# A change to a kernel

A Trainium2 kernel in raw Bass for eight cores. Each change is traced through the code before it is run; then its result is given, and at the end why.

## The inputs

From the reference program:

~~~python
kernel_name = 'mk_seq_postln_d1_jaxref_1024_9dcb24'
def setup_inputs(seed: int = 0):
    np.random.seed(seed)
    _w = jnp.asarray
    def _L0_attn_setup():
        import jax, jax.numpy as jnp
        import numpy as np
        B, S, D = (4, 2048, 1024)
        key = jax.random.key(seed)
        k1, k2 = jax.random.split(key)
        x = jax.random.normal(k1, (B, S, D), dtype=jnp.float32)
        W = jax.random.normal(k2, (2 * D, D), dtype=jnp.float32) * 0.02
        return {'x': x, 'W': W}
    _L0_attn_in = _L0_attn_setup()
    def _L0_ffn_setup():
        import jax, jax.numpy as jnp
        import numpy as np
        DIM = 1024
        def _reference_tuple_inner(x, W_r, W_k, W_v, mu_r, mu_k):
            B, T, C = x.shape
            x_prev = jnp.concatenate([jnp.zeros((B, 1, C), x.dtype), x[:, :-1, :]], axis=1)
            xr = mu_r * x + (1.0 - mu_r) * x_prev
            xk = mu_k * x + (1.0 - mu_k) * x_prev
            r = jax.nn.sigmoid(jnp.einsum('btc,dc->btd', xr, W_r))
            k = jnp.einsum('btc,dc->btd', xk, W_k)
            k_act = jnp.square(jax.nn.relu(k))
            out = r * jnp.einsum('btc,dc->btd', k_act, W_v)
            new_state = x[:, -1, :]
            return (out, new_state)
        key = jax.random.key(seed)
        ks = jax.random.split(key, 6)
        B, T, C = (8, 2048, DIM)
        x = jax.random.normal(ks[0], (B, T, C), dtype=jnp.float32)
        s = 1.0 / np.sqrt(C)
        W_r = jax.random.uniform(ks[1], (C, C), jnp.float32, -s, s)
        W_k = jax.random.uniform(ks[2], (C, C), jnp.float32, -s, s)
        W_v = jax.random.uniform(ks[3], (C, C), jnp.float32, -s, s)
        mu_r = jax.random.uniform(ks[4], (C,), jnp.float32)
        mu_k = jax.random.uniform(ks[5], (C,), jnp.float32)
        return {'x': x, 'W_r': W_r, 'W_k': W_k, 'W_v': W_v, 'mu_r': mu_r, 'mu_k': mu_k}
    _L0_ffn_in = _L0_ffn_setup()
    _d = {
        "L0_attn_x": _L0_attn_in["x"],
        "L0_attn_W": _L0_attn_in["W"],
        "L0_ffn_W_r": _L0_ffn_in["W_r"],
        "L0_ffn_W_k": _L0_ffn_in["W_k"],
        "L0_ffn_W_v": _L0_ffn_in["W_v"],
        "L0_ffn_mu_r": _L0_ffn_in["mu_r"],
        "L0_ffn_mu_k": _L0_ffn_in["mu_k"],
    }
    _x0 = _d["L0_attn_x"]
    _d["L0_attn_x"] = jax.random.normal(jax.random.fold_in(jax.random.key(seed), 1), (8, 2048, 1024), dtype=_x0.dtype)
    del _x0
    return _d
~~~

## The kernel

This version passes the check below. Lines that stand in the diff are not repeated here, as marked.

~~~python
import contextlib
import numpy as np
import concourse.bass as bass
import concourse.mybir as mybir
from concourse.bass_utils import run_bass_kernel_spmd
F32 = mybir.dt.float32
BF16 = mybir.dt.bfloat16
AF = mybir.ActivationFunctionType
ALU = mybir.AluOpType
AX = mybir.AxisListType
S, D = 2048, 1024
NCH = D // 128
NQ = S // 128
EPS = 1e-5
BASE = 16_416
KB = 1024
NST = 6
def build_program():
    nc = bass.Bass("TRN2", target_bir_lowering=False)
    def din(name, shape):
        return nc.dram_tensor(name, shape, F32, kind="ExternalInput").ap()
    x0_d = din("x0", [D, S])
    xtok_d = din("xtok", [S, D])
    wk_d, wv_d = din("wk", [D, D]), din("wv", [D, D])
    fr_d, fk_d, fv_d = din("fr", [D, D]), din("fk", [D, D]), din("fv", [D, D])
    mur_d, muk_d = din("mur", [128, NCH]), din("muk", [128, NCH])
    ident_d, mask_d = din("identm", [128, 128]), din("maskadd", [128, 128])
    y_d = nc.dram_tensor("y", [S, D], F32, kind="ExternalOutput").ap()
    x1_d = nc.dram_tensor("x1", [S, D], F32, kind="Internal").ap()
    x1t_d = nc.dram_tensor("x1t", [D, S], F32, kind="Internal").ap()
    def at(name, shape, dt, off):
        return nc.alloc_sbuf_tensor_at(name, shape, dt, offset=BASE + off, align_bytes=4).ap()
    def hilo(name, n, w, off):
        hi = at(name + "H", [128, n * w], BF16, off).rearrange("p (c w) -> p c w", w=w)
        lo = at(name + "L", [128, n * w], BF16, off + 2 * n * w).rearrange("p (c w) -> p c w", w=w)
        return hi, lo
    oA, oB, oC, oD, oE = 0, 32 * KB, 64 * KB, 96 * KB, 128 * KB
# ... lines 38 to 44 stand in the diff
    WK, WV = hilo("WK", 8, 1024, oD), hilo("WV", 8, 1024, oE)
    XP = [hilo("XP0", 8, 512, oF), hilo("XP1", 8, 512, oG), hilo("XP2", 8, 512, oF), hilo("XP3", 8, 512, oG)]
    XQ = [hilo("XQ0", 8, 512, oE + 16 * KB), hilo("XQ1", 8, 512, oG),
          hilo("XQ2", 8, 512, oE + 16 * KB), XP[3]]
    STG = [at(f"STG{i}", [128, 512], F32, oST + i * 2 * KB) for i in range(NST)]
# ... lines 50 to 62 stand in the diff
    IDN = at("IDN", [128, 128], F32, oM)
    MASK = at("MASK", [128, 128], F32, oM + 512)
    MUR = at("MUR", [128, NCH], F32, oM + 1024)
    MUK = at("MUK", [128, NCH], F32, oM + 1056)
    NEGM = at("NEGM", [128, 1], F32, oM + 1088)
    MX4 = at("MX4", [128, 4], F32, oM + 1104)
    Z4 = at("Z4", [128, 4], F32, oM + 1120)
    ZC = at("ZC", [128, 1], F32, oM + 1136)
    RZ = [at(f"RZ{i}", [128, 1], F32, oM + 1140 + 4 * i) for i in range(2)]
    BN = at("BN", [128, 12], F32, oM + 1152)
    MV = [at(f"MV{i}", [128, 2], F32, oM + 1200 + 8 * i) for i in range(2)]
    VE = [at(f"VE{i}", [128, 1], F32, oM + 1216 + 4 * i) for i in range(2)]
    RS = [at(f"RS{i}", [128, 1], F32, oM + 1224 + 4 * i) for i in range(2)]
    NEGH = at("NEGH", [128, 1], F32, oM + 1232)
    CONST0 = nc.alloc_sbuf_tensor_at("CONST0", [128, 1], F32, offset=BASE + oM + 1236, align_bytes=4)
    nc.const_aps.register(F32, 0.0, CONST0.ap())
    PS = [nc.alloc_psum_tensor(f"ps{i}", [128, 512], F32).ap() for i in range(8)]
    stack = contextlib.ExitStack()
    def sem(name):
        return stack.enter_context(nc.semaphore(name))
    ld_c = sem("ld_c")
    ld_st = [sem(f"ld_st{i}") for i in range(NST)]
    ld_z, st_x1, st_xt = ([sem(f"{n}{i}") for i in range(2)] for n in ("ld_z", "st_x1", "st_xt"))
    ld_xt = sem("ld_xt")
    ld_x1, st_y = ([sem(f"{n}{i}") for i in range(3)] for n in ("ld_x1", "st_y"))
    pe_p, pe_s, pe_t, pe_pv, pe_f = sem("pe_p"), sem("pe_s"), sem("pe_t"), sem("pe_pv"), sem("pe_f")
    v_step, v_st, v_p, v_pt = sem("v_step"), sem("v_st"), sem("v_p"), sem("v_pt")
    v_negm, v_z, v_var, v_x1 = sem("v_negm"), sem("v_z"), sem("v_var"), sem("v_x1")
    v_mx, v_mix, v_sq, v_ka = sem("v_mx"), sem("v_mix"), sem("v_sq"), sem("v_ka")
# ... lines 92 to 98 stand in the diff
        def ws(d, h, cc, w):
# ... lines 100 to 109 stand in the diff
            return xs((n - 32) // 8, cc, XP[(n - 32) // 8])
# ... lines 111 to 118 stand in the diff
    def G(q):
        return q // 4 + 1
    def first(q):
        return sum(G(p) for p in range(q + 1, NQ))
    def wid(q, g):
        return min(512, (q + 1) * 128 - g * 512)
    def t_p(q, g):
        return first(q) + 2 * max(0, NQ - 2 - q) + g
    def t_x(q, i):
        return (t_p(q - 1, 0) + G(q - 1) if q > 0 else 70) + i
# ... lines 129 to 137 stand in the diff
                sy.wait_ge(v_st, n - NST + 1)
            sy.dma_start(out=STG[n % NST], in_=chunk(n)[0]).then_inc(ld_st[n % NST], 16)
        for n in range(4):
            load(n)
        sy.dma_start(out=IDN, in_=ident_d).then_inc(ld_c, 16)
# ... lines 143 to 179 stand in the diff
            if n + 3 < 16:
                load_x1(n + 3)
        for i in range(3):
            sy.wait_ge(st_y[i], 16 * ((16 - i + 2) // 3))
    def gpsimd_program(gp):
        def load_z(q):
            gp.dma_start(out=Z[q % 2], in_=xtok_d[q * 128:(q + 1) * 128, :]).then_inc(ld_z[q % 2], 16)
# ... lines 187 to 192 stand in the diff
        load_z(14)
# ... lines 194 to 199 stand in the diff
                gp.wait_ge(a_xt, 2 * m + i + 1)
                dst = x1t_d[i * 512:(i + 1) * 512, q * 128:(q + 1) * 128].rearrange("(c p) s -> p c s", p=128)
                gp.dma_start(out=dst, in_=XTS[i].rearrange("p (c s) -> p c s", s=128)).then_inc(st_xt[i], 16)
# ... lines 203 to 226 stand in the diff
                        c = slice((4 * h + j) * 128, (4 * h + j + 1) * 128)
                        a = (WK[0][:, cc, c], WK[1][:, cc, c])
                        b = (x[0][:, cc, :], x[1][:, cc, :])
                    else:
                        a = tuple(y[:, cc, j * 128:(j + 1) * 128] for y in x)
                        b = tuple(y[:, cc, h * 512:(h + 1) * 512] for y in WV)
                    mm = triple(PS[(ss % 2) * 4 + j], a, b, cc == 0, cc == NCH - 1)
                    if cc == NCH - 1:
                        mm.then_inc(pe_p, 1)
        def scores(q):
            if q in (11, 7, 3):
                te.wait_ge(v_st, 72 + 8 * (2 - q // 4))
            x = XQ[q // 4]
            c = slice((q % 4) * 128, (q % 4 + 1) * 128)
            for g in range(G(q)):
                w = wid(q, g)
                if q < 15:
                    te.wait_ge(a_exp, first(q + 1) + g + 1)
                elif g < 3:
                    te.wait_ge(v_p, 60)
                else:
                    te.wait_ge(v_p, 64)
                for dc in range(NCH):
                    mm = triple(PS[g][:, 0:w], (x[0][:, dc, c], x[1][:, dc, c]),
                                (K[g][0][:, dc, 0:w], K[g][1][:, dc, 0:w]), dc == 0, dc == NCH - 1)
                mm.then_inc(pe_s, 1)
        def bank_free(e):
            if e < 2:
                te.wait_ge(v_p, 64)
            elif t_kind[e - 2][0] == "p":
                te.wait_ge(v_pt, t_kind[e - 2][1] + 1)
            else:
                te.wait_ge(a_xt, t_kind[e - 2][1] + 1)
        def flip_p(q, g):
            e = t_p(q, g)
            te.wait_ge(a_exp, first(q) + g + 1)
            bank_free(e)
            for j in range(wid(q, g) // 128):
                c = g * 512 + j * 128
                mm = te.transpose(PS[4 + e % 2][:, j * 128:(j + 1) * 128], PROB[:, c:c + 128], IDN)
            mm.then_inc(pe_t, 1)
        def flip_x(q, i):
            e = t_x(q, i)
            te.wait_ge(v_x1, NQ - q)
            bank_free(e)
            for j in range(4):
# ... lines 273 to 278 stand in the diff
            n = G(q)
            flip_p(q, 0)
            if n > 1:
# ... lines 282 to 287 stand in the diff
                if g == n - 1 and q < 15:
                    flip_x(q + 1, 0)
                if g == 0 and q < 15:
                    te.wait_ge(v_z, 15 - q)
                te.wait_ge(v_pt, first(q) + g + 1)
                pt = PT[(first(q) + g) % 2]
                nj = wid(q, g) // 128
                for j in range(nj):
                    ph, pl = pt[:, j * 128:(j + 1) * 128], pt[:, 512 + j * 128:512 + (j + 1) * 128]
                    vh, vl = V[g][0], V[g][1]
                    beg, end = g == 0 and j == 0, g == n - 1 and j == nj - 1
                    te.matmul(PS[6], ph, vh[:, j, 0:512], start=beg, stop=False)
                    te.matmul(PS[7], ph, vh[:, j, 512:1024], start=beg, stop=False)
                    te.matmul(PS[6], ph, vl[:, j, 0:512], start=False, stop=False)
                    te.matmul(PS[7], ph, vl[:, j, 512:1024], start=False, stop=False)
                    te.matmul(PS[6], pl, vh[:, j, 0:512], start=False, stop=end)
                    mm = te.matmul(PS[7], pl, vh[:, j, 512:1024], start=False, stop=end)
                    if j == nj - 1:
# ... lines 306 to 348 stand in the diff
        done = [0]
        def step(ins):
            ins.then_inc(v_step, 1)
            done[0] += 1
            ve.wait_ge(v_step, done[0])
        def minus(out, high, full):
            return ve.scalar_tensor_tensor(out, high, -1.0, full, op0=ALU.mult, op1=ALU.add)
        def low_st(a, b):
            for n in range(a, b):
                _, hi, lo = chunk(n)
                ve.wait_ge(a_st, n + 1)
                minus(lo, hi, STG[n % NST]).then_inc(v_st, 1)
        def low_p(ss):
            kind, h, tt = proj(ss)
            for j in range(4):
                ve.wait_ge(a_p, 4 * ss + j + 1)
                ps = PS[(ss % 2) * 4 + j]
                if kind == "K":
                    minus(K[tt][1][:, 4 * h + j, :], K[tt][0][:, 4 * h + j, :], ps).then_inc(v_p, 1)
                else:
                    c = slice(h * 512, (h + 1) * 512)
# ... lines 370 to 380 stand in the diff
        low_st(48, 56)
        for ss in range(4, 8):
            low_p(ss)
        low_st(56, 64)
        for ss in range(8, 16):
            low_p(ss)
        def row_max(q, g):
            w = wid(q, g)
            ve.wait_ge(pe_s, first(q) + g + 1)
            if g == G(q) - 1:
                d = PS[g][:, w - 128:w]
                step(ve.tensor_tensor(d, d, MASK, op=ALU.add))
            step(ve.reduce_max(MX4[:, g:g + 1], PS[g][:, 0:w], axis=AX.X))
        def neg_max(q):
            ve.reduce_max(NEGM, MX4[:, 0:G(q)], axis=AX.X, negate=True).then_inc(v_negm, 1)
        def low_p_t(q, g):
            k, w = first(q) + g, wid(q, g)
            ve.wait_ge(a_pt, k + 1)
            minus(PT[k % 2][:, 512:512 + w], PT[k % 2][:, 0:w],
                  PS[4 + t_p(q, g) % 2][:, 0:w]).then_inc(v_pt, 1)
        def inv_sum(q):
            ve.wait_ge(a_exp, first(q) + G(q))
            step(ve.reduce_sum(ZC, Z4[:, 0:G(q)], axis=AX.X))
            step(ve.tensor_scalar_mul(ZC, ZC, 2.0))
            step(ve.reciprocal(RZ[q % 2], ZC))
        def variance(m, src, eps):
            for h in range(2):
                st = ve.bn_stats(BN[:, 6 * h:6 * h + 6], src[:, h * 512:(h + 1) * 512])
            step(st)
            step(ve.bn_aggr(MV[m % 2], BN))
            ve.tensor_scalar_add(VE[m % 2], MV[m % 2][:, 1:2], eps).then_inc(v_var, 1)
        def normal(m, buf):
            ve.wait_ge(g_rs, m + 1)
            return ve.tensor_scalar(buf, buf, MV[m % 2][:, 0:1], RS[m % 2],
                                    op0=ALU.subtract, op1=ALU.mult)
        def attn_rows(q):
            ve.wait_ge(ld_z[q % 2], 16 * ((15 - q) // 2 + 1))
            ve.wait_ge(pe_pv, first(q) + G(q))
            z = Z[q % 2]
            ve.scalar_tensor_tensor(z[:, 0:512], PS[6], RZ[q % 2], z[:, 0:512],
                                    op0=ALU.mult, op1=ALU.add)
            ve.scalar_tensor_tensor(z[:, 512:1024], PS[7], RZ[q % 2], z[:, 512:1024],
                                    op0=ALU.mult, op1=ALU.add).then_inc(v_z, 1)
            ve.wait_ge(v_z, 16 - q)
# ... lines 425 to 442 stand in the diff
        neg_max(15)
        for q in range(15, -1, -1):
            low_p_t(q, 0)
            if G(q) > 1:
                low_p_t(q, 1)
            inv_sum(q)
            if q < 15:
                attn_rows(q + 1)
            if q > 0:
                row_max(q - 1, 0)
            if q < 15:
                normal(14 - q, Z[(q + 1) % 2]).then_inc(v_x1, 1)
            for g in range(1, G(q - 1) if q > 0 else 0):
                row_max(q - 1, g)
            if q > 0:
# ... lines 458 to 500 stand in the diff
                c = slice(h * 512, (h + 1) * 512)
# ... lines 502 to 508 stand in the diff
                step(ve.tensor_tensor(x1[:, c], x1[:, c], r, op=ALU.add))
                if h == 1:
                    variance(16 + n, x1, EPS)
# ... lines 512 to 522 stand in the diff
            for n in range(a, b):
                sc.wait_ge(ld_st[n % NST], 16 * (n // NST + 1))
                sc.copy(chunk(n)[1], STG[n % NST]).then_inc(a_st, 1)
        def high_p(ss):
            kind, h, tt = proj(ss)
            for j in range(4):
                sc.wait_ge(pe_p, 4 * ss + j + 1)
                ps = PS[(ss % 2) * 4 + j]
                if kind == "K":
# ... lines 532 to 542 stand in the diff
        high_st(48, 56)
        for ss in range(4, 8):
            high_p(ss)
        high_st(56, 64)
        for ss in range(8, 16):
            high_p(ss)
        def expo(q, g):
            w = wid(q, g)
            if g == 0:
                sc.wait_ge(v_negm, 16 - q)
            if q < 15:
                sc.wait_ge(pe_t, t_p(q + 1, g) + 1)
            sc.activation(out=PROB[:, g * 512:g * 512 + w], in_=PS[g][:, 0:w], func=AF.Exp,
                          bias=NEGM, scale=1.0, accum_out=Z4[:, g:g + 1]).then_inc(a_exp, 1)
        def high_p_t(q, g):
            k, w = first(q) + g, wid(q, g)
            sc.wait_ge(pe_t, t_p(q, g) + 1)
            if k >= 2:
                sc.wait_ge(pe_pv, k - 1)
            sc.copy(PT[k % 2][:, 0:w], PS[4 + t_p(q, g) % 2][:, 0:w]).then_inc(a_pt, 1)
        def rows_t(q):
            for i in range(2):
                sc.wait_ge(pe_t, t_x(q, i) + 1)
                if q < 15:
                    sc.wait_ge(st_xt[i], 16 * (15 - q))
                sc.copy(XTS[i], PS[4 + t_x(q, i) % 2]).then_inc(a_xt, 1)
# ... lines 569 to 575 stand in the diff
        for q in range(15, -1, -1):
            high_p_t(q, 0)
            if G(q) > 1:
                high_p_t(q, 1)
            for g in range(2):
                if q > 0 and g < G(q - 1):
                    expo(q - 1, g)
            for g in range(2, G(q)):
# ... lines 584 to 635 stand in the diff
        blk.tensor(tensor_program)
        blk.vector(vector_program)
        blk.scalar(scalar_program)
    stack.close()
    return nc
_NC_CACHE = []
def kernel(L0_attn_x, L0_attn_W, L0_ffn_W_r, L0_ffn_W_k, L0_ffn_W_v, L0_ffn_mu_r, L0_ffn_mu_k):
    x = np.asarray(L0_attn_x, dtype=np.float32)
    wat = np.asarray(L0_attn_W, np.float32)
    def flip(w):
        return np.ascontiguousarray(np.asarray(w, np.float32).T)
    def cols(m):
        return np.ascontiguousarray(np.asarray(m, np.float32).reshape(NCH, 128).T)
    mask = np.where(np.arange(128)[None, :] <= np.arange(128)[:, None], np.float32(0.0), np.float32(-1e30))
    if not _NC_CACHE:
        _NC_CACHE.append(build_program())
    nc = _NC_CACHE[0]
    shared = {"wk": flip(wat[:D]), "wv": flip(wat[D:]), "fr": flip(L0_ffn_W_r), "fk": flip(L0_ffn_W_k),
              "fv": flip(L0_ffn_W_v), "mur": cols(L0_ffn_mu_r), "muk": cols(L0_ffn_mu_k),
              "identm": np.eye(128, dtype=np.float32), "maskadd": mask.astype(np.float32)}
    in_maps = [dict(shared, x0=flip(x[b]), xtok=np.ascontiguousarray(x[b])) for b in range(8)]
    res = run_bass_kernel_spmd(nc, in_maps, core_ids=list(range(8)))
    return np.stack([np.asarray(r["y"]) for r in res.results], axis=0).astype(np.float32)
~~~

## The check

Each version is built for the chip and then run in the instruction-level simulator with its race detector on. The run must end, and the outputs must be finite and agree with the reference within bounds. A version can fail by a data race, a semaphore race, a deadlock, NaN or inf, wrong values, a read of memory that it has not written, or a refusal by the build. The simulator fills memory that was never written with NaN and refuses most reads of bytes that still belong to an earlier tile.

## Change 1, to the kernel above

~~~diff
--- before.py
+++ after.py
@@ -38,7 +38,8 @@
     oF = 160 * KB
     oG = oF + 16 * KB + 32
     oST = oG + 16 * KB
-    oM = oST + NST * 2 * KB
+    oX = oST + NST * 2 * KB
+    oM = oX + 2 * KB
     K = [hilo("K0", 8, 512, oA), hilo("K1", 8, 512, oB), hilo("K2", 8, 512, oC), hilo("K3", 8, 512, oE)]
     V = [hilo("V0", 4, 1024, oA + 16 * KB), hilo("V1", 4, 1024, oB + 16 * KB),
          hilo("V2", 4, 1024, oC + 16 * KB), hilo("V3", 4, 1024, oF)]
@@ -50,13 +51,13 @@
     PROB = at("PROB", [128, 2048], F32, oD)
     PT = [at(f"PT{i}", [128, 1024], BF16, oD + 8 * KB + i * 2 * KB) for i in range(2)]
     Z = [at(f"Z{i}", [128, 1024], F32, oD + 12 * KB + i * 4 * KB) for i in range(2)]
-    XTS = [at(f"XTS{i}", [128, 512], F32, oD + 20 * KB + i * 2 * KB) for i in range(2)]
-    MA = [at(f"MA{i}", [128, 512], F32, oD + 24 * KB + i * 2 * KB) for i in range(3)]
-    FR, FK, FV = hilo("FR", 8, 1024, oC), hilo("FK", 8, 1024, oB), hilo("FV", 8, 1024, oA)
-    XR, XK = hilo("XR", 8, 512, oE), hilo("XK", 8, 512, oG)
+    XTS = [at(f"XTS{i}", [128, 512], F32, oD + 24 * KB + i * 2 * KB) for i in range(2)]
+    MA = [at(f"MA{i}", [128, 512], F32, o) for i, o in enumerate((oD + 20 * KB, oD + 22 * KB, oX))]
+    FK, FR, FV = hilo("FK", 8, 1024, oC), hilo("FR", 8, 1024, oB), hilo("FV", 8, 1024, oA)
+    XK, XR = hilo("XK", 8, 512, oE), hilo("XR", 8, 512, oE + 16 * KB)
     X1T = at("X1T", [128, 8 * 513], F32, oF).rearrange("p (c w) -> p c w", w=513)
-    KA = hilo("KA", 8, 512, oD)
-    R = at("R", [128, 4 * 1024], F32, oE + 16 * KB).rearrange("p (c w) -> p c w", w=1024)
+    KA = hilo("KA", 8, 512, oG)
+    R = at("R", [128, 4 * 1024], F32, oD).rearrange("p (c w) -> p c w", w=1024)
     X1 = [at(f"X1_{i}", [128, 1024], F32, oD + 16 * KB + i * 4 * KB) for i in range(3)]
     KT = [at(f"KT{i}", [128, 512], F32, oD + 28 * KB + i * 2 * KB) for i in range(2)]
     MB = [at(f"MB{i}", [128, 512], F32, oST + i * 2 * KB) for i in range(3)]
@@ -92,7 +93,7 @@
     v_v, v_y, v_init = sem("v_v"), sem("v_y"), sem("v_init")
     a_st, a_p, a_pt, a_exp = sem("a_st"), sem("a_p"), sem("a_pt"), sem("a_exp")
     a_xt, a_mh, a_r, a_k, a_kh = sem("a_xt"), sem("a_mh"), sem("a_r"), sem("a_k"), sem("a_kh")
-    g_rs = sem("g_rs")
+    g_rs, g_d = sem("g_rs"), sem("g_d")
     def chunk(n):
         def xs(tt, cc, x):
             return x0_d[cc * 128:(cc + 1) * 128, tt * 512:(tt + 1) * 512], x[0][:, cc, :], x[1][:, cc, :]
@@ -100,10 +101,8 @@
             c = slice(h * 512, (h + 1) * 512)
             return d[cc * 128:(cc + 1) * 128, c], w[0][:, cc, c], w[1][:, cc, c]
         cc = n % 8
-        if n < 16:
-            return xs(0, n // 2, XP[0]) if n % 2 == 0 else ws(wk_d, 0, n // 2, WK)
         if n < 24:
-            return ws(wk_d, 1, cc, WK)
+            return xs(0, n // 3, XP[0]) if n % 3 == 0 else ws(wk_d, n % 3 - 1, n // 3, WK)
         if n < 40:
             return ws(wv_d, (n - 24) // 8, cc, WV)
         if n < 64:
@@ -111,8 +110,12 @@
         if n < 88:
             return xs(10 - n // 8, cc, XQ[10 - n // 8])
         w = (n - 88) // 16
-        return ws((fr_d, fk_d, fv_d)[w], (n - 88) // 8 % 2, cc, (FR, FK, FV)[w])
-    N_WR, N_WK, N_WV = 88, 104, 120
+        return ws((fk_d, fr_d, fv_d)[w], (n - 88) // 8 % 2, cc, (FK, FR, FV)[w])
+    N_WK, N_WR, N_WV, N_ALL = 88, 104, 120, 136
+    CASTS = {15: (64, 68), 14: (68, 72), 12: (72, 76), 11: (76, 80), 8: (80, 84), 7: (84, 88),
+             6: (88, 92), 5: (92, 96), 4: (96, 100), 3: (100, 104), 2: (104, 108), 1: (108, 112)}
+    MIXES = {9: (0, 3), 8: (3, 6), 7: (6, 8), 1: (8, 10), 0: (10, 13)}
+    TILES = {3: (0, 1), 2: (1, 2), 1: (2, 4), 0: (4, 6)}
     def proj(ss):
         tt, j = ss // 4, ss % 4
         return ("V" if (j >= 2) != (tt == 3) else "K"), j % 2, tt
@@ -129,9 +132,13 @@
     t_kind = {t_p(q, g): ("p", first(q) + g) for q in range(NQ) for g in range(G(q))}
     t_kind.update({t_x(q, i): ("x", 2 * (NQ - 1 - q) + i) for q in range(NQ) for i in range(2)})
     def mix_dst(n):
-        return (XR if n // 8 % 2 == 0 else XK), n % 8, (MUR if n // 8 % 2 == 0 else MUK)
+        return (XK if n // 8 % 2 == 0 else XR), n % 8, (MUK if n // 8 % 2 == 0 else MUR)
     def mtmp(n):
-        return MA if n < 16 else MB
+        return (MA if n < 24 else MB)[n % 3]
+    def bank(g):
+        return 1 + g % 3 if g < 8 else (3, 0, 6, 7, 1, 2, 4, 5)[g % 8]
+    def gate_tile(j):
+        return j % 4, j // 4
     def sync_program(sy):
         def load(n):
             if n >= NST:
@@ -143,37 +150,41 @@
         sy.dma_start(out=MASK, in_=mask_d).then_inc(ld_c, 16)
         sy.dma_start(out=MUR, in_=mur_d).then_inc(ld_c, 16)
         sy.dma_start(out=MUK, in_=muk_d).then_inc(ld_c, 16)
-        for n in range(4, 80):
+        for n in range(4, 86):
             load(n)
         def load_x1t(i):
             tt = 3 - i
             src = x1t_d.rearrange("(c p) s -> p c s", p=128)
+            for h in range(2):
+                sy.wait_ge(st_xt[h], 16 * min(16, 17 - 4 * tt))
             if tt > 0:
                 sy.dma_start(out=X1T, in_=src[:, :, tt * 512 - 1:(tt + 1) * 512]).then_inc(ld_xt, 16)
             else:
                 sy.dma_start(out=X1T[:, :, 1:513], in_=src[:, :, 0:512]).then_inc(ld_xt, 16)
         sy.wait_ge(pe_pv, first(12) + 4)
-        sy.wait_ge(st_xt[0], 16 * 5)
-        sy.wait_ge(st_xt[1], 16 * 5)
         load_x1t(0)
-        for n in range(80, 136):
+        for n in range(86, N_WV):
+            load(n)
+        sy.wait_ge(v_mix, 16)
+        load_x1t(1)
+        for n in range(N_WV, N_ALL):
             load(n)
         def load_x1(n):
             if n >= 3:
                 sy.wait_ge(st_y[n % 3], 16 * (n // 3))
             t = (3 - n // 4) * 4 + n % 4
             sy.dma_start(out=X1[n % 3], in_=x1_d[t * 128:(t + 1) * 128, :]).then_inc(ld_x1[n % 3], 16)
-        sy.wait_ge(v_mix, 16)
+        sy.wait_ge(v_mix, 24)
         for i in range(2):
             sy.wait_ge(st_x1[i], 16 * 8)
             sy.wait_ge(st_xt[i], 16 * 16)
         for n in range(3):
             load_x1(n)
         for n in range(16):
-            if n % 4 == 0 and n < 12:
-                i = n // 4 + 1
-                sy.wait_ge(v_mix, 16 * i)
-                load_x1t(i)
+            if n % 4 == 0 and 0 < n < 12:
+                i = n // 4
+                sy.wait_ge(v_mix, 16 * i + 16)
+                load_x1t(i + 1)
             t = (3 - n // 4) * 4 + n % 4
             sy.wait_ge(v_y, n + 1)
             sy.dma_start(out=y_d[t * 128:(t + 1) * 128, :], in_=X1[n % 3]).then_inc(st_y[n % 3], 16)
@@ -187,6 +198,15 @@
         def rstd(m):
             gp.wait_ge(v_var, m + 1)
             gp.tensor_tensor(RS[m % 2], VE[m % 2], NEGH, op=ALU.pow).then_inc(g_rs, 1)
+        def change(n):
+            cc = n % 8
+            if n % 16 == 0:
+                gp.wait_ge(ld_xt, 16 * (n // 16 + 1))
+            if n == 24:
+                gp.wait_ge(v_st, N_ALL)
+            if n >= 3:
+                gp.wait_ge(v_mix, n - 2)
+            gp.tensor_tensor(mtmp(n), X1T[:, cc, 1:513], X1T[:, cc, 0:512], op=ALU.subtract).then_inc(g_d, 1)
         gp.wait_ge(v_init, 1)
         gp.wait_ge(pe_p, 64)
         load_z(15)
@@ -194,6 +214,8 @@
         for q in range(15, -1, -1):
             m = 15 - q
             rstd(m)
+            if q == 0:
+                change(15)
             gp.wait_ge(v_x1, m + 1)
             gp.dma_start(out=x1_d[q * 128:(q + 1) * 128, :], in_=Z[q % 2]).then_inc(st_x1[q % 2], 16)
             for i in range(2):
@@ -203,24 +225,50 @@
             if q >= 2:
                 gp.wait_ge(st_x1[q % 2], 16 * (m // 2 + 1))
                 load_z(q - 2)
-        for n in range(16):
-            rstd(16 + n)
+            if q - 1 in MIXES:
+                for n in range(*MIXES[q - 1]):
+                    change(n)
+            if q == 1:
+                change(13)
+                change(14)
+        for i in range(4):
+            if i < 3:
+                if i == 2:
+                    gp.wait_ge(v_mix, 48)
+                    gp.memset(X1T[:, :, 0:1], 0.0)
+                for j in range(8):
+                    change(16 * (i + 1) + j)
+            for j in range(8):
+                if i < 3:
+                    change(16 * (i + 1) + 8 + j)
+                if j % 2 == 1:
+                    rstd(16 + 4 * i + j // 2)
     def tensor_program(te):
         def triple(out, a, b, at_first, at_last):
             te.matmul(out, a[0], b[0], start=at_first, stop=False)
             te.matmul(out, a[0], b[1], start=False, stop=False)
             return te.matmul(out, a[1], b[0], start=False, stop=at_last)
-        for ss in range(16):
+        def key_tile(j, cc, tt):
+            c = slice(j * 128, (j + 1) * 128)
+            return triple(PS[j], (WK[0][:, cc, c], WK[1][:, cc, c]),
+                          (XP[tt][0][:, cc, :], XP[tt][1][:, cc, :]), cc == 0, cc == NCH - 1)
+        for cc in range(NCH):
+            te.wait_ge(v_st, 3 * cc + 2)
+            for j in range(8):
+                if j == 4:
+                    te.wait_ge(v_st, 3 * cc + 3)
+                mm = key_tile(j, cc, 0)
+                if cc == NCH - 1:
+                    mm.then_inc(pe_p, 1)
+        for ss in range(2, 16):
             kind, h, tt = proj(ss)
             for cc in range(NCH):
-                if ss == 0:
-                    te.wait_ge(v_st, 2 * cc + 2)
-                elif ss < 4:
+                if ss < 4:
                     te.wait_ge(v_st, 8 + 8 * ss + cc + 1)
                 elif ss % 4 == 0:
                     te.wait_ge(v_st, 32 + 8 * tt + cc + 1)
                 for j in range(4):
-                    if cc == 0 and ss >= 2:
+                    if cc == 0:
                         te.wait_ge(v_p, 4 * (ss - 2) + j + 1)
                     x = XP[tt]
                     if kind == "K":
@@ -273,6 +321,53 @@
                 c = i * 512 + j * 128
                 mm = te.transpose(PS[4 + e % 2][:, j * 128:(j + 1) * 128], Z[q % 2][:, c:c + 128], IDN)
             mm.then_inc(pe_t, 1)
+        def ffn_tile(g):
+            i, j = g // 24, g % 24
+            ps = PS[bank(g)]
+            if j == 0:
+                te.wait_ge(v_mix, 16 * i + 8)
+                te.wait_ge(v_st, N_WK + 8)
+            elif j == 4:
+                te.wait_ge(v_st, N_WK + 16)
+            elif j == 8:
+                te.wait_ge(v_mix, 16 * i + 16)
+                te.wait_ge(v_st, N_WR + 8)
+            elif j == 12:
+                te.wait_ge(v_st, N_WR + 16)
+            elif j == 16:
+                te.wait_ge(v_ka, 8 * i + 8)
+                te.wait_ge(v_st, N_ALL)
+            if g < 3:
+                te.wait_ge(a_exp, first(4) + 2)
+            elif g < 9:
+                te.wait_ge(a_k, g - 2)
+            elif g == 9:
+                te.wait_ge(a_exp, 40)
+            elif g < 12:
+                te.wait_ge(v_z, 16)
+            elif g < 14:
+                te.wait_ge(a_k, g - 5)
+            elif g < 16:
+                te.wait_ge(a_xt, 32)
+            elif j < 8:
+                te.wait_ge(v_v, 8 * (i - 1) + j + 1)
+            elif j < 16:
+                te.wait_ge(a_k, 8 * i + j - 8 + 1)
+            else:
+                te.wait_ge(a_r, 8 * i + j - 16 + 1)
+            for cc in range(NCH):
+                if j < 8:
+                    a = tuple(y[:, cc, j * 128:(j + 1) * 128] for y in FK)
+                    b = tuple(y[:, cc, :] for y in XK)
+                elif j < 16:
+                    tc, h = gate_tile(j - 8)
+                    a = tuple(y[:, cc, tc * 128:(tc + 1) * 128] for y in XR)
+                    b = tuple(y[:, cc, h * 512:(h + 1) * 512] for y in FR)
+                else:
+                    a = tuple(y[:, cc, (j // 2 - 8) * 128:(j // 2 - 7) * 128] for y in KA)
+                    b = tuple(y[:, cc, (j % 2) * 512:(j % 2 + 1) * 512] for y in FV)
+                mm = triple(ps, a, b, cc == 0, cc == NCH - 1)
+            mm.then_inc(pe_f, 1)
         te.wait_ge(ld_c, 64)
         scores(15)
         for q in range(15, -1, -1):
@@ -282,6 +377,9 @@
                 flip_p(q, 1)
             if q > 0:
                 scores(q - 1)
+            if q in TILES:
+                for g in range(*TILES[q]):
+                    ffn_tile(g)
             for g in range(n):
                 if 1 <= g < n - 1:
                     flip_p(q, g + 1)
@@ -306,43 +404,9 @@
                         mm.then_inc(pe_pv, 1)
                     if g == n - 1 and j == 0 and q < 15:
                         flip_x(q + 1, 1)
-        for g in range(96):
-            i, j = g // 24, g % 24
-            ps = PS[g % 8]
-            if j == 0:
-                te.wait_ge(v_mix, 16 * i + 8)
-                te.wait_ge(v_st, N_WK)
-            elif j == 8:
-                te.wait_ge(v_mix, 16 * i + 16)
-                te.wait_ge(v_st, N_WV)
-            elif j == 16:
-                te.wait_ge(v_ka, 8 * i + 8)
-                te.wait_ge(v_st, N_WV + 16)
-            if g < 4:
-                te.wait_ge(a_exp, 40)
-            elif g < 6:
-                te.wait_ge(a_xt, 32)
-            elif g < 8:
-                te.wait_ge(v_z, 16)
-            elif j < 8:
-                te.wait_ge(v_v, 8 * (i - 1) + j + 1)
-            elif j < 16:
-                te.wait_ge(a_r, 8 * i + j - 8 + 1)
-            else:
-                te.wait_ge(a_k, 8 * i + j - 16 + 1)
-            for cc in range(NCH):
-                if j < 8:
-                    a = tuple(y[:, cc, (j // 2) * 128:(j // 2 + 1) * 128] for y in XR)
-                    b = tuple(y[:, cc, (j % 2) * 512:(j % 2 + 1) * 512] for y in FR)
-                elif j < 16:
-                    a = tuple(y[:, cc, (j - 8) * 128:(j - 7) * 128] for y in FK)
-                    b = tuple(y[:, cc, :] for y in XK)
-                else:
-                    a = tuple(y[:, cc, (j // 2 - 8) * 128:(j // 2 - 7) * 128] for y in KA)
-                    b = tuple(y[:, cc, (j % 2) * 512:(j % 2 + 1) * 512] for y in FV)
-                mm = triple(ps, a, b, cc == 0, cc == NCH - 1)
-            mm.then_inc(pe_f, 1)
-            if g == 1:
+        for g in range(6, 96):
+            ffn_tile(g)
+            if g == 8:
                 flip_x(0, 0)
                 flip_x(0, 1)
     def vector_program(ve):
@@ -370,11 +434,10 @@
                     minus(V[tt][1][:, j, c], V[tt][0][:, j, c], ps).then_inc(v_p, 1)
         ve.memset(NEGH, -0.5)
         ve.memset(CONST0.ap(), 0.0).then_inc(v_init, 1)
-        low_st(0, 24)
+        low_st(0, 34)
         low_p(0)
-        low_st(24, 32)
         low_p(1)
-        low_st(32, 40)
+        low_st(34, 40)
         low_p(2)
         low_st(40, 48)
         low_p(3)
@@ -425,18 +488,24 @@
             variance(15 - q, z, EPS / 4)
         def mix(n):
             _, cc, mu = mix_dst(n)
-            t = mtmp(n)
-            if n % 8 == 0 and n // 8 % 2 == 0:
-                ve.wait_ge(ld_xt, 16 * (n // 16 + 1))
-            if n > 0:
-                ve.wait_ge(v_mx, n)
-            step(ve.tensor_tensor(t[0], X1T[:, cc, 1:513], X1T[:, cc, 0:512], op=ALU.subtract))
-            ve.scalar_tensor_tensor(t[1 + n % 2], t[0], mu[:, cc:cc + 1], X1T[:, cc, 0:512],
+            ve.wait_ge(g_d, n + 1)
+            ve.scalar_tensor_tensor(mtmp(n), mtmp(n), mu[:, cc:cc + 1], X1T[:, cc, 0:512],
                                     op0=ALU.mult, op1=ALU.add).then_inc(v_mx, 1)
         def low_mix(n):
             dst, cc, _ = mix_dst(n)
             ve.wait_ge(a_mh, n + 1)
-            minus(dst[1][:, cc, :], dst[0][:, cc, :], mtmp(n)[1 + n % 2]).then_inc(v_mix, 1)
+            minus(dst[1][:, cc, :], dst[0][:, cc, :], mtmp(n)).then_inc(v_mix, 1)
+        def mixes(a, b):
+            for n in range(a, b):
+                mix(n)
+                if n > a:
+                    low_mix(n - 1)
+            low_mix(b - 1)
+        def key_rows(k):
+            ve.wait_ge(a_k, k + 1)
+            ve.tensor_tensor(KT[k % 2], KT[k % 2], KT[k % 2], op=ALU.mult).then_inc(v_sq, 1)
+            ve.wait_ge(a_kh, k + 1)
+            minus(KA[1][:, k % 8, :], KA[0][:, k % 8, :], KT[k % 2]).then_inc(v_ka, 1)
         ve.wait_ge(ld_c, 64)
         for g in range(4):
             row_max(15, g)
@@ -458,43 +527,35 @@
                 neg_max(q - 1)
             for g in range(2, G(q)):
                 low_p_t(q, g)
-            if q in (15, 14):
-                low_st(64 + 4 * (15 - q), 68 + 4 * (15 - q))
-            elif q in (11, 10):
-                low_st(72 + 4 * (11 - q), 76 + 4 * (11 - q))
-            elif q in (8, 7):
-                low_st(80 + 4 * (8 - q), 84 + 4 * (8 - q))
-                n0 = 4 * (8 - q)
-                mix(n0)
-                for n in range(n0 + 1, n0 + 4):
-                    mix(n)
-                    low_mix(n - 1)
-                low_mix(n0 + 3)
-            elif q in (6, 5):
-                low_st(N_WR + 8 * (6 - q), N_WR + 8 + 8 * (6 - q))
+            if q in CASTS:
+                low_st(*CASTS[q])
+            if q in TILES:
+                for k in range(*TILES[q]):
+                    key_rows(k)
+            if q in MIXES:
+                mixes(*MIXES[q])
         attn_rows(0)
+        mixes(13, 15)
+        key_rows(6)
         normal(15, Z[0]).then_inc(v_x1, 1)
+        mixes(15, 16)
+        key_rows(7)
         for i in range(4):
             for j in range(8):
+                if i > 0:
+                    if j == 0:
+                        n = 4 * i - 1
+                        normal(16 + n, X1[n % 3]).then_inc(v_y, 1)
+                    key_rows(8 * i + j)
+            for j in range(8):
                 if i == 0:
-                    low_st(N_WK + 2 * j, N_WK + 2 * j + 2)
-                elif j == 0:
-                    n = 4 * i - 1
-                    normal(16 + n, X1[n % 3]).then_inc(v_y, 1)
-                mix(16 * i + 8 + j)
-                if j > 0:
-                    low_mix(16 * i + 8 + j - 1)
-            low_mix(16 * i + 15)
-            for j in range(8):
-                k = 8 * i + j
-                if i == 0:
-                    low_st(N_WV + 2 * j, N_WV + 2 * j + 2)
-                ve.wait_ge(a_k, k + 1)
-                ve.tensor_tensor(KT[k % 2], KT[k % 2], KT[k % 2], op=ALU.mult).then_inc(v_sq, 1)
-                ve.wait_ge(a_kh, k + 1)
-                minus(KA[1][:, j, :], KA[0][:, j, :], KT[k % 2]).then_inc(v_ka, 1)
-            if i == 2:
-                ve.memset(X1T[:, :, 0:1], 0.0)
+                    low_st(N_WR + 8 + 3 * j, N_WR + 8 + 3 * j + 3)
+                if i < 3:
+                    mix(16 * (i + 1) + j)
+                    if j > 0:
+                        low_mix(16 * (i + 1) + j - 1)
+            if i < 3:
+                low_mix(16 * (i + 1) + 7)
             for j in range(8):
                 tc, h = j // 2, j % 2
                 n = 4 * i + tc
@@ -502,7 +563,7 @@
                 x1 = X1[n % 3]
                 r = R[:, tc, c]
                 ve.wait_ge(pe_f, 24 * i + 17 + j)
-                ve.tensor_tensor(r, r, PS[j], op=ALU.mult).then_inc(v_v, 1)
+                ve.tensor_tensor(r, r, PS[bank(24 * i + 16 + j)], op=ALU.mult).then_inc(v_v, 1)
                 if h == 0:
                     ve.wait_ge(ld_x1[n % 3], 16 * (n // 3 + 1))
                 ve.wait_ge(v_v, 8 * i + j + 1)
@@ -512,11 +573,11 @@
                 elif tc > 0:
                     normal(16 + n - 1, X1[(n - 1) % 3]).then_inc(v_y, 1)
                 if i < 3:
-                    mix(16 * (i + 1) + j)
+                    mix(16 * (i + 1) + 8 + j)
                     if j > 0:
-                        low_mix(16 * (i + 1) + j - 1)
+                        low_mix(16 * (i + 1) + 8 + j - 1)
             if i < 3:
-                low_mix(16 * (i + 1) + 7)
+                low_mix(16 * (i + 1) + 15)
         normal(31, X1[15 % 3]).then_inc(v_y, 1)
     def scalar_program(sc):
         def high_st(a, b):
@@ -532,11 +593,10 @@
                     sc.copy(K[tt][0][:, 4 * h + j, :], ps).then_inc(a_p, 1)
                 else:
                     sc.copy(V[tt][0][:, j, h * 512:(h + 1) * 512], ps).then_inc(a_p, 1)
-        high_st(0, 24)
+        high_st(0, 34)
         high_p(0)
-        high_st(24, 32)
         high_p(1)
-        high_st(32, 40)
+        high_st(34, 40)
         high_p(2)
         high_st(40, 48)
         high_p(3)
@@ -569,7 +629,25 @@
         def high_mix(n):
             dst, cc, _ = mix_dst(n)
             sc.wait_ge(v_mx, n + 1)
-            sc.copy(dst[0][:, cc, :], mtmp(n)[1 + n % 2]).then_inc(a_mh, 1)
+            sc.copy(dst[0][:, cc, :], mtmp(n)).then_inc(a_mh, 1)
+        def key_rows(k):
+            sc.wait_ge(pe_f, 24 * (k // 8) + k % 8 + 1)
+            if k >= 2:
+                sc.wait_ge(v_ka, k - 1)
+            sc.activation(out=KT[k % 2], in_=PS[bank(24 * (k // 8) + k % 8)], func=AF.Relu).then_inc(a_k, 1)
+            sc.wait_ge(v_sq, k + 1)
+            sc.copy(KA[0][:, k % 8, :], KT[k % 2]).then_inc(a_kh, 1)
+        def casts(q):
+            if q == 12:
+                sc.wait_ge(pe_s, first(12) + 4)
+            elif q == 8:
+                sc.wait_ge(pe_s, first(8) + 3)
+            elif q == 6:
+                sc.wait_ge(pe_pv, first(8) + 3)
+            elif q == 2:
+                sc.wait_ge(pe_pv, first(4) + 2)
+            if q in CASTS:
+                high_st(*CASTS[q])
         sc.wait_ge(v_init, 1)
         for g in range(4):
             expo(15, g)
@@ -584,52 +662,42 @@
                 high_p_t(q, g)
                 if g < G(q - 1):
                     expo(q - 1, g)
-            if q < 15:
+            if 3 < q < 15:
                 rows_t(q + 1)
-            if q in (15, 14):
-                high_st(64 + 4 * (15 - q), 68 + 4 * (15 - q))
-            elif q in (11, 10):
-                if q == 11:
-                    sc.wait_ge(pe_s, first(12) + 4)
-                high_st(72 + 4 * (11 - q), 76 + 4 * (11 - q))
-            elif q in (8, 7):
-                if q == 8:
-                    sc.wait_ge(pe_s, first(8) + 3)
-                high_st(80 + 4 * (8 - q), 84 + 4 * (8 - q))
-                for n in range(4 * (8 - q), 4 * (8 - q) + 4):
+            casts(q)
+            if q in TILES:
+                for k in range(*TILES[q]):
+                    key_rows(k)
+                rows_t(q + 1)
+            if q in MIXES:
+                for n in range(*MIXES[q]):
                     high_mix(n)
-            elif q in (6, 5):
-                if q == 6:
-                    sc.wait_ge(pe_pv, first(8) + 3)
-                high_st(N_WR + 8 * (6 - q), N_WR + 8 + 8 * (6 - q))
+        for n in (13, 14):
+            high_mix(n)
+        key_rows(6)
+        high_mix(15)
+        key_rows(7)
+        sc.wait_ge(pe_pv, 40)
         for i in range(4):
             for j in range(8):
+                if i > 0:
+                    key_rows(8 * i + j)
+            for j in range(8):
                 if i == 0:
-                    if j == 0:
-                        sc.wait_ge(pe_pv, first(4) + 2)
-                        sc.wait_ge(pe_s, 40)
-                    if j == 2:
-                        rows_t(0)
-                    high_st(N_WK + 2 * j, N_WK + 2 * j + 2)
-                high_mix(16 * i + 8 + j)
-                sc.wait_ge(pe_f, 24 * i + j + 1)
-                sc.activation(out=R[:, j // 2, (j % 2) * 512:(j % 2 + 1) * 512], in_=PS[j],
+                    high_st(N_WR + 8 + 3 * j, N_WR + 8 + 3 * j + 3)
+                tc, h = gate_tile(j)
+                sc.wait_ge(pe_f, 24 * i + 9 + j)
+                if i == 0 and j == 3:
+                    sc.wait_ge(st_x1[0], 16 * 8)
+                sc.activation(out=R[:, tc, h * 512:(h + 1) * 512], in_=PS[bank(24 * i + 8 + j)],
                               func=AF.Sigmoid).then_inc(a_r, 1)
-            for j in range(8):
-                k = 8 * i + j
-                if i == 0:
-                    high_st(N_WV + 2 * j, N_WV + 2 * j + 2)
-                    if j == 0:
-                        sc.wait_ge(st_x1[0], 16 * 8)
-                sc.wait_ge(pe_f, 24 * i + 9 + j)
-                if k >= 2:
-                    sc.wait_ge(v_ka, k - 1)
-                sc.activation(out=KT[k % 2], in_=PS[j], func=AF.Relu).then_inc(a_k, 1)
-                sc.wait_ge(v_sq, k + 1)
-                sc.copy(KA[0][:, j, :], KT[k % 2]).then_inc(a_kh, 1)
+                if i == 0 and j == 0:
+                    rows_t(0)
+                if i < 3:
+                    high_mix(16 * (i + 1) + j)
             if i < 3:
                 for j in range(8):
-                    high_mix(16 * (i + 1) + j)
+                    high_mix(16 * (i + 1) + 8 + j)
     with nc.Block() as blk:
         blk.sync(sync_program)
         blk.gpsimd(gpsimd_program)
~~~

### Trace

1. The diff, in order.
- Layout: new 2 KB `oX`; `oM` moves up. `XTS`, `MA`, `FK`/`FR`, `XK`/`XR`, `KA` and `R` get new places.
- New semaphore `g_d`. `chunk` interleaves x and both WK halves for n<24, and fk now precedes fr. New tables `CASTS`, `MIXES`, `TILES`.
- `mtmp` is one of three buffers; new `bank` and `gate_tile`.
- sync: loads split at 86 and `N_WV`; X1T load 1 waits for `v_mix` 16, and the x1 loads for 24.
- gpsimd: `change` does the subtraction, and the memset of X1T column 0 moves here.
- tensor: the first 8 key tiles share a cc loop; `ffn_tile` runs 0–5 inside attention and 6–95 after.
- vector and scalar: `mixes`, `key_rows` and `casts` follow the tables; the FFN order is k, r, v.

2. Space. `oM` = 206*1024+32 = 210976. The last byte is 16416+210976+1236+4 = 228632, below 229376. X1T takes 16416 bytes from `oF` and ends exactly at `oG`; `KA` takes 16 KB and ends at `oST`. It fits.

3. First phase. For cc=0 the tensor engine waits for `v_st` 2 (x, WK half 0), then 3 for j=4. cc=7 waits for 23 and 24. `pe_p` reaches 8 in order j=0..7, which `high_p(0)` and `high_p(1)` expect. ss=2 waits for `v_st` 25..32 and ss=3 for up to 40; `low_st(0, 34)` and `low_st(34, 40)` supply them. Banks are gated by `v_p` 4*(ss-2)+j+1.

4. Casts over live operands.
- 72..75 enter XQ1 (`oG`) after `pe_s` first(12)+4=16, the last use of XQ3.
- 80..83 enter `oE+16K` after scores(8).
- FK enters `oC` after `pe_pv` first(8)+3, the last use of V2.
- FR enters `oB` at q=2 after PV(4).
- FV starts at 120, after `sc.wait_ge(pe_pv, 40)`.
- scores(7) needs 80, given at q=11; scores(3) needs 88, given at q=7.

5. Does sync deadlock at its new waits? load(85) needs `v_st` 80, reached at q=11, before `change(0)` is needed at vector q=9. load(119) needs 114; vector j=0 runs `low_st(112,115)` before `mix(16)`. `v_mix` 16 comes from `mixes(15, 16)`, ahead of that loop, so X1T load 1 can start. Its `st_xt` count 9 covers rows q=15..7, column 1023 included. Loads 2 and 3 wait for `v_mix` 32 and 48 after `v_y` 4 and 8, both given at the top of i=1 and i=2. No cycle.

6. Temporaries. change(3) waits for `v_mix` 1 and change(15) for 13; mixes 10..12 give 13 before then. change(24) first uses MB, over STG, after `v_st` 136. MA0 and MA1 lie under X1_1, whose load waits for `v_mix` 24. X1_2 over XTS waits for `st_xt` 256, and X1_0 over Z1 for `st_x1`.

7. XK and XR. n=0 writes K3's bytes at q=9, after scores(12). n=8 writes XQ0's bytes at q=1, after `expo(0,0)`, whose `v_negm` follows scores(0). n=16 is written by scalar after `pe_f` 9, past all key tiles; n=24 after `pe_f` 16.

8. Banks. Tiles 0..7 use 1,2,3,1,2,3,1,2, free after a_exp first(4)+2, then reused after `a_k` g-2. Tile 8 (bank 3) waits for a_k 6, tile 5's. Tile 9 (bank 0) waits for a_exp 40; 10 and 11 (6, 7) for v_z 16; 12 (1) for a_k 7 and 13 (2) for a_k 8; 14 and 15 (4, 5) for a_xt 32. Tile 16 waits for a_r 1, tile 24 for v_v 1, and tile 32 (bank 3, after tile 24) for a_k 9. All match the last reader.

9. R and KA. R tc=0..2 covers PROB and PT, which are finished by pe_pv 40. tc=3 covers Z0: j=3 waits for `st_x1[0]` 128, and `rows_t(0)` at j=0 has already waited for the flips that read Z0. For i=1, `key_rows` waits on `v_sq` increments that come after vector's reads of R. KA is rewritten after `pe_f` 25, past tiles 16..23.

10. Progress at the end of attention. Tile 8 needs `v_mix` 16. That needs change(15), preceded on gpsimd by rstd(15), whose `v_var` 16 comes from `attn_rows(0)`. Vector's `normal(15)` then has g_rs 16. `flip_x(0, ·)` after tile 8 needs `v_x1` 16, already given. In the FFN, rstd(16) follows change(25); variance(16) at j=1 precedes mix(25), and `normal(16)` comes at j=2. No cycle.

11. The moved memset. On gpsimd, i=2: `gp.wait_ge(v_mix, 48)`, `gp.memset(X1T[:, :, 0:1], 0.0)`, then at once `change(48)`. Is the old column 0 still being read? No, `v_mix` 48 closes that. Does the load collide? No, it writes `1:513`.

12. Does anything order the memset's write before change(48)'s read of `X1T[:, cc, 0:512]`? The memset increments nothing. change(48) waits for `ld_xt` 64, which sync's DMA raises after its own waits for `v_mix` 48 and `st_xt`, and for `v_mix` 46. Neither depends on the memset. The removed form had vector memset followed by several `step` waits and v_v waits before its first mix(48), so completion was observed. Here there is a bare read-after-write on one engine.

13. Is engine order enough? The Trainium skill's GPSIMD page says completion gates only what waits on the semaphore and does not hold back the next Pool instruction. Its stale case is about partitions another core wrote; here each core reads its own 16, so that page does not show stale bytes on the chip. For Vector, the DVE page says a same-engine read after write needs a semaphore, and this kernel puts `step` or a wait on every such pair. A detector that follows semaphores would see an unordered pair. In time, the DMA gives the tiny memset a wide margin, so the values would be right. Vector's mix(48) also reads column 0 and relies on `g_d` 49, which covers the memset only through the same engine order.

14. Weighing. Layout, banks, casts and progress all close. The one open access is memset to change(48) on X1T column 0. Finite, right values are likely in time order, so the forecast is a reported race rather than wrong numbers. It rests on whether the detector accepts program order on GpSimd, which stays uncertain.

Verdict before the run: it fails with a data race (chance of passing: 42 in 100).

### Result

The version failed with a data race.

~~~text
RaceCondition: Single-core race (core 0)
READ(X1T_103) without proper synchronization with prior op WRITE(X1T_103) which is Pool instruction #141, but this READ is only synchronized with Pool instructions through #140.
Prior Instruction I-768 :  PL Memset out=[dt.float32@X1T_103_set:[[4104, 128], [513, 8]]] mode=Const constant=0 
Current Instruction I-771 :  PL TensorTensor out=[dt.float32@MB0_112_set:[[512, 128], [1, 512]]] in=[dt.float32@X1T_103_set+1:[[4104, 128], [1, 512]], dt.float32@X1T_103_set:[[4104, 128], [1, 512]]] op=AluOpType.subtract  update:S[g_d]++1
~~~

## Trying a fix

Step 12 found this fault. The prior write, Pool instruction #141 (I-768), is `gp.memset(X1T[:, :, 0:1], 0.0)`; the read, I-771, is `change(48)`, synchronized only through #140. The memset needs its own count, waited for before `change(48)`; that also covers `mix(48)` through `g_d`.

~~~diff
--- before.py
+++ after.py
@@ -94,5 +94,5 @@
     a_st, a_p, a_pt, a_exp = sem("a_st"), sem("a_p"), sem("a_pt"), sem("a_exp")
     a_xt, a_mh, a_r, a_k, a_kh = sem("a_xt"), sem("a_mh"), sem("a_r"), sem("a_k"), sem("a_kh")
-    g_rs, g_d = sem("g_rs"), sem("g_d")
+    g_rs, g_d, g_zero = sem("g_rs"), sem("g_d"), sem("g_zero")
     def chunk(n):
         def xs(tt, cc, x):
@@ -236,5 +236,6 @@
                 if i == 2:
                     gp.wait_ge(v_mix, 48)
-                    gp.memset(X1T[:, :, 0:1], 0.0)
+                    gp.memset(X1T[:, :, 0:1], 0.0).then_inc(g_zero, 1)
+                    gp.wait_ge(g_zero, 1)
                 for j in range(8):
                     change(16 * (i + 1) + j)
~~~

The memset runs once, so `g_zero` reaches exactly 1, and the wait depends on nothing else. It puts the write before `change(48)`, whose `g_d` count then carries it to `mix(48)`. No other count or address moves. The remaining risk is a second fault in the last block, which the report may have hidden; changes 48 to 63 repeat the buffer pattern of the block before, so that risk is small. Chance of passing: 88 in 100.

The patched version failed with a data race.

~~~text
RaceCondition: Single-core race (core 0)
READ(R_106) without proper synchronization with prior op WRITE(R_106) which is Activation instruction #469, but this READ is only synchronized with Activation instructions through #466.
Prior Instruction I-9901 : ACT Activation out=[dt.float32@R_106_set+512:[[4096, 128], [1, 512]]] in=[dt.float32@ps1_set:[[512, 128], [1, 512]], 0, 1, 0] func=ActivationFunctionType.Sigmoid  update:S[a_r]++1
Current Instruction I-8776 : DVE TensorTensor out=[dt.float32@R_106_set+512:[[4096, 128], [1, 512]]] in=[dt.float32@R_106_set+512:[[4096, 128], [1, 512]], dt.float32@ps0_set:[[512, 128], [1, 512]]] op=AluOpType.mult  update:S[v_v]++1
~~~

### A second try, on top of the first

The memset race is gone; a fault that it hid now shows. The write I-9901 (#469) is a `Sigmoid` from `ps1` into `R` at +512, tc=0, h=1. Under `gate_tile` that is j=4, counted as `a_r` 8*i+5. The read I-8776 multiplies the same half at vector's j=1 with `ps0`, after `pe_f` 24*i+18. Tile 24*i+17 waited only for `a_r` 8*i+2, three Activation instructions short: #466. The old order wrote and read the halves alike; `gate_tile` broke that. For i<3 `low_mix(16 * (i + 1) + 7)` waits for `a_mh` raised after all eight sigmoids; i=3 has no mixes. Vector must wait for the half's own count, 8*i+4*h+tc+1. Placed at the multiply, it covers every half and leaves the bank waits alone.

~~~diff
--- before.py
+++ after.py
@@ -564,4 +564,5 @@
                 x1 = X1[n % 3]
                 r = R[:, tc, c]
+                ve.wait_ge(a_r, 8 * i + 4 * h + tc + 1)
                 ve.wait_ge(pe_f, 24 * i + 17 + j)
                 ve.tensor_tensor(r, r, PS[bank(24 * i + 16 + j)], op=ALU.mult).then_inc(v_v, 1)
~~~

`gate_tile` gives sigmoid j = 4*h+tc, so the wait counts exactly the write of the half that is read. The largest count is 24+4+3+1 = 32, the total of `a_r`. No deadlock follows: those sigmoids need only tiles 8 to 15 of the block and mixes that vector issues earlier. The banks, `KA`, `X1` and `rstd` counts also close in block 3. A further hidden fault there is the remaining risk. Chance of passing: 90 in 100.

The patched version passed the check.

The run confirms both waits together; it was not run on a chip. They cure both faults: each supplies a missing completion order. Pool gives up any overlap of the memset with `change(48)`. For i<3 the `a_r` wait adds no order, because `low_mix` gave it. Forecast 2's "need only tiles 8 to 15" is false: at i=0, `sc.wait_ge(st_x1[0], 16 * 8)`, `high_st` and `rows_t(0)` also stand before sigmoids. "Vector must wait for the half's own count" is too strict, since a later count such as 8*i+8 also covers it.

## Why change 1 failed

The first rule comes from the message: Pool program order does not order a write before a later Pool read. Before the change the memset stood on Vector, where a `v_v` wait and a `step` wait on later Vector instructions came before the first read in `mix(48)`.

The first repair's run gives the second rule: a wait on a matmul's count covers only the Scalar work that the tensor engine had waited for, directly or through another engine's count. Before the change all eight sigmoids of a block stood before its first `Relu` on Scalar, and both Vector and tiles 16 to 23 of the block waited for `a_k` counts raised by those `Relu`s, so every half was covered whatever its order. The change put the key rows ahead of the sigmoids and left tile 24*i+16+j with a wait for `a_r` 8*i+j+1, which would cover the half it is multiplied with only if the halves were still written in the order in which Vector reads them; `gate_tile` writes them in another.

On a chip the memset pair likely does no harm. Both operands span the same 128 partitions, so each Q7 core reads what it wrote. The Trainium skill's GPSIMD page says a core starts the next instruction once its share is finished, and names stale reads across cores. The `R` read has no such protection; if a sigmoid ran late, Vector would multiply an old value.

The trace in hindsight. Steps 11 to 13 decided the first fault and named the real pair. The result settles the doubt that step 14 left open: program order on Pool is not accepted. Step 12 overstates one thing: the old form had not "several `step` waits and v_v waits" between the memset and `mix(48)`, but one `v_v` wait and one `step` wait, both at j=0; its conclusion stands.

Step 14 is false: "The one open access is memset to change(48)". Step 9 never tested Vector's read of `R` against the sigmoid's write of the same half, and step 8 matched `a_r` to banks alone. At i=3, j=1 needs `a_r` 29 and tile 89 waited for 26; j=3 needs 30 against 28; j=5 needs 31 against 30. At j=7 both are 32. The run of the first try reported this read once the memset was ordered, and the patched version covers the three short halves with one wait.

To carry over. When a write moves to the engine that reads the same bytes next, check that the read comes after an explicit drain or a wait on an increment raised by the write itself or by a later compute instruction of that engine. When the production order of tiles changes, recount each consumer's semaphore value per tile, the last trip included.
